# A change to a kernel

A Trainium2 kernel in Tile. Each change is traced through the code before it is run; then its result is given, and at the end why.

## The inputs

From the reference program:

~~~python
kernel_name = 'mk_sandwich_d1_jaxref_r4_2120cc'
_drawn_inputs = setup_inputs
def setup_inputs(seed: int=0):
    np.random.seed(seed)
    _w = jnp.asarray
    def _L0_attn_setup():
        import jax, jax.numpy as jnp
        import numpy as np
        DIM = 512
        HIDDEN = 1024
        BATCH = 4
        SEQ = 512
        key = jax.random.key(seed)
        ks = jax.random.split(key, 4)
        scale_in = 1.0 / np.sqrt(DIM)
        scale_out = 1.0 / np.sqrt(HIDDEN)
        return {'x': jax.random.normal(ks[0], (BATCH, SEQ, DIM), dtype=jnp.float32), 'W_in': jax.random.normal(ks[1], (HIDDEN, DIM), dtype=jnp.float32) * scale_in, 'b_in': jnp.zeros((HIDDEN,), dtype=jnp.float32), 'W_out': jax.random.normal(ks[2], (DIM, HIDDEN), dtype=jnp.float32) * scale_out, 'b_out': jnp.zeros((DIM,), dtype=jnp.float32), 'gamma': jnp.ones((HIDDEN,), dtype=jnp.float32), 'beta': jnp.zeros((HIDDEN,), dtype=jnp.float32)}
    _L0_attn_in = _L0_attn_setup()
    def _L0_ffn_setup():
        import jax, jax.numpy as jnp
        import numpy as np
        B, S, H, I = (1, 64, 512, 1536)
        def _quantized_matmul(x, w, scale):
            wq = w.astype(jnp.float8_e4m3fn).astype(x.dtype)
            y = jnp.einsum('bsi,io->bso', x, wq)
            return y * scale
        key = jax.random.key(seed)
        ks = jax.random.split(key, 7)
        return {'x': jax.random.normal(ks[0], (B, S, H), dtype=jnp.float32), 'gate_w': jax.random.normal(ks[1], (H, I), dtype=jnp.float32) * 0.02, 'up_w': jax.random.normal(ks[2], (H, I), dtype=jnp.float32) * 0.02, 'down_w': jax.random.normal(ks[3], (I, H), dtype=jnp.float32) * 0.02, 'gate_scale': jax.random.uniform(ks[4], (I,), dtype=jnp.float32, minval=0.5, maxval=1.5), 'up_scale': jax.random.uniform(ks[5], (I,), dtype=jnp.float32, minval=0.5, maxval=1.5), 'down_scale': jax.random.uniform(ks[6], (H,), dtype=jnp.float32, minval=0.5, maxval=1.5)}
    _L0_ffn_in = _L0_ffn_setup()
    _d = {'L0_attn_x': _L0_attn_in['x'], 'L0_attn_W_in': _L0_attn_in['W_in'], 'L0_attn_b_in': _L0_attn_in['b_in'], 'L0_attn_W_out': _L0_attn_in['W_out'], 'L0_attn_b_out': _L0_attn_in['b_out'], 'L0_attn_gamma': _L0_attn_in['gamma'], 'L0_attn_beta': _L0_attn_in['beta'], 'L0_ffn_gate_w': _L0_ffn_in['gate_w'], 'L0_ffn_up_w': _L0_ffn_in['up_w'], 'L0_ffn_down_w': _L0_ffn_in['down_w'], 'L0_ffn_gate_scale': _L0_ffn_in['gate_scale'], 'L0_ffn_up_scale': _L0_ffn_in['up_scale'], 'L0_ffn_down_scale': _L0_ffn_in['down_scale']}
    _x0 = _d['L0_attn_x']
    _d['L0_attn_x'] = jax.random.normal(jax.random.fold_in(jax.random.key(seed), 1), (2, 1024, 512), dtype=_x0.dtype)
    del _x0
    return _d
def setup_inputs(seed=0):
    import zlib
    import numpy as np
    out = dict(_drawn_inputs(seed))
    spreads = {'L0_attn_b_in': (0.0, 0.1),
     'L0_attn_b_out': (0.0, 0.1),
     'L0_attn_gamma': (1.0, 0.2),
     'L0_attn_beta': (0.0, 0.1)}
    factors = {}
    for name, (base, spread) in spreads.items():
        noise = np.random.default_rng([zlib.crc32(name.encode()), seed]).standard_normal(out[name].shape)
        drawn = base * np.exp(spread * noise) if base else spread * noise
        out[name] = jnp.asarray(drawn.astype(out[name].dtype))
    for name, factor in factors.items():
        out[name] = (out[name] * factor).astype(out[name].dtype)
    return out
~~~

## The kernel

This version passes the check below.

~~~python
from contextlib import ExitStack
from itertools import islice
import concourse.bass as bass
import concourse.tile as tile
from concourse import mybir
from concourse._compat import with_exitstack
from concourse.masks import make_identity
F32 = mybir.dt.float32
F32R = mybir.dt.float32r
F8 = mybir.dt.float8e4
I32 = mybir.dt.int32
AF = mybir.ActivationFunctionType
ALU = mybir.AluOpType
AX = mybir.AxisListType
PSUM = bass.MemoryType.PSUM
P = 128
EPS = 1e-5
EXP_MASK = 0x7F800000
HALF_BIT = 0x00400000
MAGIC_MIN = 1.5 * 2.0**14
F8_OVER = 1.58e33
G = 8
WARM = 80
@with_exitstack
def segmented(
    ctx: ExitStack,
    tc: tile.TileContext,
    x: bass.AP,
    w_in: bass.AP,
    w_out: bass.AP,
    per_hidden: bass.AP,
    per_ffn: bass.AP,
    b_out: bass.AP,
    down_scale: bass.AP,
    gate_w: bass.AP,
    up_w: bass.AP,
    down_w: bass.AP,
    out: bass.AP,
    flag: bass.AP,
    pool,
):
    nc = tc.nc
    B, S, D = x.shape
    H = w_in.shape[1]
    I = gate_w.shape[1]
    ND, NH, NI = D // P, H // P, I // P
    L = S // G
    GB = G * B
    WG = G - 1
    TT = P // GB
    K = 2 * TT
    N = K * GB
    NB = L // K
    def halved(k):
        return k < 2
    def tokens(t, i):
        k, j = divmod(i, 2)
        if halved(k):
            return t.rearrange("b (g s) d -> s (b g) d", g=G)[i * TT : (i + 1) * TT]
        return t[j].rearrange("(g s) d -> s g d", g=G)[k * K : (k + 1) * K]
    const = ctx.enter_context(tc.tile_pool(name="const", bufs=1))
    weights = ctx.enter_context(tc.tile_pool(name="weights", bufs=1))
    states = ctx.enter_context(tc.tile_pool(name="states", bufs=1))
    small = ctx.enter_context(tc.tile_pool(name="small", bufs=4))
    dram = ctx.enter_context(tc.tile_pool(name="dram", bufs=2, space=bass.MemoryType.DRAM))
    ps_t = ctx.enter_context(tc.tile_pool(name="ps_t", bufs=1, space=PSUM))
    ps_y = ctx.enter_context(tc.tile_pool(name="ps_y", bufs=2, space=PSUM))
    ps_d = ctx.enter_context(tc.tile_pool(name="ps_d", bufs=2, space=PSUM))
    ps_g = ctx.enter_context(tc.tile_pool(name="ps_g", bufs=3, space=PSUM))
    gate_sb = weights.tile([P, ND, I], F32R, name="gate_sb")
    up_sb = weights.tile([P, ND, I], F32R, name="up_sb")
    down_sb = weights.tile([P, NI, D], F32R, name="down_sb")
    wout_sb = weights.tile([P, NH, D], F32, name="wout_sb")
    const.tile([P, 8], F32, name="pad")
    hid = const.tile([P, 3, NH], F32, name="hid")
    ident = const.tile([P, P], F32, name="ident")
    mhalf = const.tile([P, 1], F32, name="mhalf")
    bias_u = const.tile([P, NH], F32, name="bias_u")
    coef = const.tile([P, NH, B, G], F32, name="coef")
    coefw = const.tile([P, NH, B, WG], F32, name="coefw")
    ones = const.tile([P, 1], F32, name="ones")
    idle = const.tile([P, N], mybir.dt.bfloat16, name="idle")
    ffs = const.tile([P, 2, NI], F32, name="ffs")
    bout_bc = const.tile([P, D], F32, name="bout_bc")
    dsc_bc = const.tile([P, D], F32, name="dsc_bc")
    W_PIECE = 768
    pieces = [
        t.rearrange("p c n -> p (c n)")[:, i : i + W_PIECE]
        for t in (gate_sb, up_sb, down_sb)
        for i in range(0, ND * I, W_PIECE)
    ]
    n_sums = len(pieces)
    sums = const.tile([P, n_sums], F32, name="sums")
    def constants():
        make_identity(nc, ident)
        nc.gpsimd.memset(mhalf, -0.5)
    def constants_hid():
        nc.vector.tensor_tensor(bias_u, hid[:, 0, :], hid[:, 1, :], ALU.add)
        for c in (coef, coefw):
            c = c.rearrange("p h b g -> p h (b g)")
            nc.vector.tensor_copy(c, hid[:, 2, :].unsqueeze(2).broadcast_to(c.shape))
    def stats(src):
        st = small.tile([P, nc.vector.BN_STATS_DIM], F32, tag="st", name="st")
        nc.vector.bn_stats(st, src)
        return mean_rstd(st)
    def mean_rstd(st):
        mv = small.tile([P, nc.vector.BN_AGGR_DIM], F32, tag="mv", name="mv", bufs=8)
        nc.vector.bn_aggr(mv, st)
        var = small.tile([P, 1], F32, tag="var", name="var")
        nc.gpsimd.tensor_scalar(var, mv[:, 1:2], EPS, 1.0, ALU.add, ALU.mult)
        rstd = small.tile([P, 1], F32, tag="rstd", name="rstd", bufs=8)
        nc.gpsimd.tensor_tensor(rstd, var, mhalf, ALU.pow)
        return mv[:, 0:1], rstd
    def transposed(pt, src):
        for dc in range(ND):
            nc.tensor.transpose(pt[:, dc, :], src[:, dc * P : (dc + 1) * P], ident)
    us = {}
    def at_step(k, t):
        return us[k][:, :, t] if halved(k) else us[k][:, :, :, t]
    def of_tile(i, hc):
        k, j = divmod(i, 2)
        if halved(k):
            return us[k][:, hc, j * TT : (j + 1) * TT].rearrange("p t b g -> p (t b g)")
        return us[k][:, hc, j].rearrange("p t g -> p (t g)")
    early = ExitStack()
    win_p = early.enter_context(tc.tile_pool(name="win_p", bufs=1))
    xp = early.enter_context(tc.tile_pool(name="xp", bufs=4))
    xw = early.enter_context(tc.tile_pool(name="xw", bufs=2))
    wst = early.enter_context(tc.tile_pool(name="wst", bufs=3))
    first = NB - WARM // K
    order = list(range(first, NB)) + list(range(first))
    held = {}
    win_sb = win_p.tile([P, ND, H], F32, name="win_sb")
    def load_x(n, j, queues=(nc.sync,)):
        i = 2 * order[n] + j
        x_t = held["x", n, j] = xp.tile([P, D], F32, tag="x", name=f"x_{i}")
        w = D // len(queues)
        for h, queue in enumerate(queues):
            at = slice(h * w, (h + 1) * w)
            queue.dma_start(out=x_t[:, at], in_=tokens(x, i)[:, :, at])
    def load_win(i):
        at = slice(i * H // 4, (i + 1) * H // 4)
        nc.sync.dma_start(out=win_sb[:, :, at], in_=w_in.rearrange("(c p) n -> p c n", p=P)[:, :, at])
    todo = []
    for dst, src in ((gate_sb, gate_w), (up_sb, up_w)):
        todo += [(dst, src, a, k, I // 3) for a in range(ND) for k in range(3)]
    todo += [(down_sb, down_w, a, 0, D) for a in range(NI)]
    n_quant = len(todo)
    def load_w(i):
        dst, src, a, k, w = todo[i]
        held["ws", i] = wst.tile([P, w], F32, tag="ws", name="ws")
        nc.sync.dma_start(out=held["ws", i], in_=src[a * P : (a + 1) * P, k * w : (k + 1) * w])
    def quant(i):
        q = held["q", i] = wst.tile([P, todo[i][4]], F8, tag="q", name="q")
        nc.scalar.activation(q, held["ws", i], AF.Copy, saturate=False)
    def expand(i, scalar=False):
        dst, _, a, k, w = todo[i]
        dst = dst[:, a, k * w : (k + 1) * w]
        if scalar:
            nc.scalar.copy(dst, held["q", i])
        else:
            nc.vector.tensor_copy(dst, held["q", i])
    HD = D // 2
    def stat(n, j, h):
        if h == 0:
            held["st", n, j] = small.tile([P, 2, nc.vector.BN_STATS_DIM], F32, tag="st2", name=f"st_{n}_{j}")
        st = held["st", n, j]
        nc.vector.bn_stats(st[:, h, :], held["x", n, j][:, h * HD : (h + 1) * HD])
        if h == 1:
            held["mr", n, j] = mean_rstd(st)
    def stat_x(n, j):
        held["mr", n, j] = stats(held["x", n, j])
    def norm(n, j, h):
        m, r = held["mr", n, j]
        xt = held["x", n, j][:, h * HD : (h + 1) * HD]
        nc.vector.tensor_scalar(xt, xt, m, r, ALU.subtract, ALU.mult)
    def trans_x(n, j):
        banks = ((ps_y, "py"), (ps_d, "pd"))
        if n == 0:
            pts = [pool.tile([P, ND // 2, P], F32, tag=tag, name=f"px_{n}_{j}_{tag}") for pool, tag in banks]
        else:
            pool, tag = banks[j]
            pt = pool.tile([P, ND, P], F32, tag=tag, name=f"px_{n}_{j}")
            pts = [pt[:, 0 : ND // 2], pt[:, ND // 2 : ND]]
        held["px", n, j] = pts
        for dc in range(ND):
            src = held["x", n, j][:, dc * P : (dc + 1) * P]
            nc.tensor.transpose(pts[2 * dc // ND][:, dc % (ND // 2), :], src, ident)
        if j == 0:
            held["xT", n] = [xw.tile([P, ND // 2, N], F32, tag=f"xT_{h}", name=f"xT_{n}_{h}") for h in range(2)]
    def copy_x(n, j, h, scalar=False):
        copy = nc.scalar.copy if scalar else nc.vector.tensor_copy
        copy(held["xT", n][h][:, :, j * P : (j + 1) * P], held["px", n, j][h])
    Q = 32
    PE_TURNS = 2
    def states_of(n):
        k = order[n]
        if k not in us:
            us[k] = states.tile([P, NH, K, B, G] if halved(k) else [P, NH, B, K, G], F32, name=f"us_{n}")
        return us[k]
    def norm_x(n, j):
        m, r = held["mr", n, j]
        xt = held["x", n, j]
        nc.vector.tensor_scalar(xt, xt, m, r, ALU.subtract, ALU.mult)
    def turn_x(n, j):
        room = states_of(n).rearrange("p a b c d -> p (a b c d)")[:, 0 : 2 * D]
        squares = held["sq", n] = room.rearrange("p (a c n) -> p a c n", a=P // Q, c=ND)
        nc.vector.transpose(
            squares[:, :, :, j * Q : (j + 1) * Q].rearrange("p a c n -> p c a n"),
            held["x", n, j].rearrange("p (c a n) -> p c a n", c=ND, a=P // Q),
        )
    def put_x(n):
        d = held["xd", n] = dram.tile([P // Q, Q, P // Q, 2 * P], F32, tag="xd", name=f"xd_{n}")
        for t in range(P // Q):
            nc.sync.dma_start(
                out=d[:, :, t].rearrange("a q x -> q a x"),
                in_=held["sq", n][t * Q : (t + 1) * Q].rearrange("q a c n -> q a (c n)"),
            )
    def get_x(n):
        held["xT", n] = []
        for h in range(2):
            xT = xw.tile([P, P // Q, ND // 2, 2 * Q], F32, tag=f"xT_{h}", name=f"xT_{n}_{h}")
            nc.sync.dma_start(
                out=xT.rearrange("p t c n -> p t (c n)"),
                in_=held["xd", n][:, :, :, h * P : (h + 1) * P].rearrange("a q t x -> (a q) t x"),
            )
            held["xT", n].append(xT)
    def mm_u(n, hc):
        states_of(n)
        pu = held["u", n, hc] = ps_g.tile([P, 2, N], F32, tag="pg", name=f"pu_{n}_{hc}")
        for dc in range(ND):
            if n < PE_TURNS:
                dst, rhs = pu[:, 0, :], held["xT", n][2 * dc // ND][:, dc % (ND // 2), :]
            else:
                dst, rhs = pu[:, 0, :].rearrange("p (t m) -> p t m", t=P // Q), held["xT", n][2 * dc // ND][:, :, dc % (ND // 2), :]
            nc.tensor.matmul(
                dst,
                lhsT=win_sb[:, dc, hc * P : (hc + 1) * P],
                rhs=rhs,
                start=(dc == 0),
                stop=(dc == ND - 1),
            )
    def evac_u(n, hc):
        dst, src = us[order[n]][:, hc].rearrange("p a b g -> p (a b g)"), held["u", n, hc][:, 0, :]
        if n >= PE_TURNS:
            dst = dst.rearrange("p (j t n) -> p t j n", j=2, n=Q)
            src = src.rearrange("p (t j n) -> p t j n", j=2, n=Q)
        nc.scalar.activation(dst, src, AF.Identity, bias=bias_u[:, hc : hc + 1])
    run = {"state": None}
    kept = []
    s0 = const.tile([P, NH, B, G], F32, name="s0")
    nc.gpsimd.memset(s0[:, :, :, 0], 0.0)
    def warm_step(k, t, last):
        z = small.tile([P, NH, B, WG], F32, tag="zw", name=f"zw_{k}_{t}", bufs=2)
        u = at_step(k, t)[:, :, :, 0:WG]
        if run["state"] is None:
            z = u
        else:
            nc.vector.tensor_tensor(z, coefw, run["state"], ALU.mult)
            nc.vector.tensor_tensor(z, z, u, ALU.add)
        s = small.tile([P, NH, B, WG], F32, tag="sw", name=f"sw_{k}_{t}", bufs=2)
        nc.scalar.activation(s, z, AF.Tanh)
        run["state"] = s
        if last:
            nc.vector.tensor_copy(s0[:, :, :, 1:G], s)
            run["state"] = s0
    def main_step(k, t):
        z = small.tile([P, NH, B, G], F32, tag="z", name=f"z_{k}_{t}", bufs=2)
        nc.vector.tensor_tensor(z, coef, run["state"], ALU.mult)
        u = run["state"] = at_step(k, t)
        nc.vector.tensor_tensor(z, z, u, ALU.add)
        nc.scalar.activation(u, z, AF.Tanh)
    def step(n, t):
        if n < WARM // K:
            warm_step(order[n], t, n == WARM // K - 1 and t == K - 1)
        else:
            main_step(order[n], t)
    both = (nc.sync, nc.scalar)
    load_x(0, 0, both)
    load_x(0, 1, both)
    nc.scalar.dma_start(out=hid, in_=per_hidden)
    nc.sync.dma_start(out=ffs, in_=per_ffn)
    load_win(0)
    load_win(1)
    load_x(1, 0)
    load_x(1, 1)
    load_win(2)
    load_win(3)
    load_x(2, 0)
    load_x(2, 1)
    for i in range(3):
        load_w(i)
    nc.vector.memset(idle, 0.0)
    nc.vector.memset(ones, 1.0)
    nc.scalar.activation(small.tile([P, 1], F32, tag="warm", name="warm", bufs=1), ones, AF.Silu)
    constants()
    for j in range(2):
        for h in range(2):
            stat(0, j, h)
    pi = ps_t.tile([P, ND, P], F32, tag="pt", name="pi")
    def busy(n):
        for _ in range(n):
            nc.tensor.matmul(pi[:, 0:2, :], lhsT=idle[:, 0:P], rhs=idle, start=True, stop=True)
    busy(26)
    for j in range(2):
        for h in range(2):
            norm(0, j, h)
        trans_x(0, j)
        busy(6 - 2 * j)
    for j in range(2):
        copy_x(0, j, 0, scalar=True)
        copy_x(0, j, 1)
    constants_hid()
    for j in range(2):
        for h in range(2):
            stat(1, j, h)
    for hc in range(NH):
        mm_u(0, hc)
        if hc in (4, 5):
            trans_x(1, hc - 4)
        if hc == 0:
            for j in range(2):
                for h in range(2):
                    norm(1, j, h)
        if hc in (5, 6):
            for h in range(2):
                copy_x(1, hc - 5, h)
        if hc == 6:
            for j in range(2):
                stat_x(2, j)
        evac_u(0, hc)
        if hc in (4, 5, 6):
            quant(hc - 4)
            expand(hc - 4)
            load_w(hc - 1)
    load_x(3, 0)
    load_x(3, 1)
    nc.sync.dma_start(out=bout_bc, in_=b_out.partition_broadcast(P))
    nc.sync.dma_start(out=dsc_bc, in_=down_scale.partition_broadcast(P))
    R = 14
    events = []
    def at(place, f, *a, **k):
        events.append((place, len(events), lambda: f(*a, **k)))
    n_steps = (WARM // K + 2) * K
    ahead = (NB - 1) * R
    for i in range(ahead):
        at(i * 16 / R, step, *divmod(i, K))
    qi = 3
    for n in range(NB - 1):
        mine = []
        for t in range(16):
            p = 16 * n + t
            if t % 2 == 0:
                at(p, mm_u, n + 1, t // 2)
            if t % 2 == 1:
                at(p, evac_u, n + 1, t // 2)
            if t in (0, 2, 4, 8, 12) and qi < n_quant and (t < 12 or n < 5):
                at(p, quant, qi)
                mine.append(qi)
                if qi + 3 < n_quant:
                    at(p, load_w, qi + 3)
                qi += 1
            if t in (4, 5, 6, 11) and mine:
                at(p, expand, mine.pop(0))
            if t == 14 and mine:
                at(p, expand, mine.pop(0), scalar=True)
            if n + 2 < NB:
                if t < 4:
                    at(p, turn_x if t % 2 else norm_x, n + 2, t // 2)
                if t == 3:
                    at(p, put_x, n + 2)
                if t == 7:
                    at(p, get_x, n + 2)
            if n + 3 < NB and t in (12, 14):
                at(p, stat_x, n + 3, (t - 12) // 2)
            if n + 4 < NB and t in (10, 11):
                at(p, load_x, n + 4, t - 10)
            if n in (1, 2, 3, 4) and t == 9:
                c = slice((n - 1) * NH // 4, n * NH // 4)
                at(p, nc.sync.dma_start, out=wout_sb[:, c], in_=w_out.rearrange("(c p) d -> p c d", p=P)[:, c])
        assert not mine
    for _, _, f in sorted(events, key=lambda e: e[:2]):
        f()
    assert qi == n_quant
    early.close()
    late = ctx.enter_context(ExitStack())
    late.enter_context(tc.tile_pool(name="shift", bufs=1)).tile([P, 48], F32, name="shift")
    hw = late.enter_context(tc.tile_pool(name="hw", bufs=2))
    yw = late.enter_context(tc.tile_pool(name="yw", bufs=2))
    fw = late.enter_context(tc.tile_pool(name="fw", bufs=2))
    own_x = ExitStack()
    xr = own_x.enter_context(tc.tile_pool(name="xr", bufs=4))
    def load_r(i):
        k, j = divmod(i, 2)
        if k < 2:
            held["x", i] = xr.tile([P, D], F32, tag="xr", name=f"xr_{i}")
        else:
            held["x", i] = us[k - 1].rearrange("p a b c d -> p (a b c d)")[:, j * D : (j + 1) * D]
        nc.sync.dma_start(out=held["x", i], in_=tokens(x, i))
    def mm_y(i, part=range(NH)):
        if part[0] == 0:
            held["py", i] = ps_y.tile([P, D], F32, tag="py", name=f"py_{i}")
        for hc in part:
            nc.tensor.matmul(
                held["py", i],
                lhsT=of_tile(i, hc),
                rhs=wout_sb[:, hc, :],
                start=(hc == 0),
                stop=(hc == NH - 1),
            )
    def y_in(i):
        y = held["y", i] = yw.tile([P, D], F32, tag="y", name=f"y_{i}", bufs=1)
        nc.vector.tensor_tensor(y, held["py", i], bout_bc, ALU.add)
        held["ymr", i] = stats(y)
    def y_resid(i):
        m, r = held["ymr", i]
        x1 = held["x", i]
        nc.vector.scalar_tensor_tensor(x1, held["y", i], r, x1, ALU.mult, ALU.add)
        c = held["c", i] = small.tile([P, 1], F32, tag="c", name=f"c_{i}", bufs=8)
        nc.gpsimd.tensor_tensor(c, m, r, ALU.mult)
        held["xmr", i] = stats(x1)
    def y_norm(i):
        m, r = held["xmr", i]
        h = held["h", i] = yw.tile([P, D], F32, tag="h", name=f"h_{i}")
        nc.vector.tensor_scalar(h, held["x", i], m, r, ALU.subtract, ALU.mult)
    def trans_h(i):
        pool, tag = (ps_d, "pd") if i == 1 else (ps_t, "pt")
        pt = held["ph", i] = pool.tile([P, ND, P], F32, tag=tag, name=f"ph_{i}")
        transposed(pt, held["h", i])
    def turn_h(i):
        j = i % 2
        room = us[0].rearrange("p a b c d -> p (a b c d)").rearrange("p (m a c n) -> p m a c n", m=2, a=P // Q, c=ND)
        squares, held["hr"] = room[:, 0], room[:, 1]
        nc.vector.transpose(
            squares[:, :, :, j * Q : (j + 1) * Q].rearrange("p a c n -> p c a n"),
            held["h", i].rearrange("p (c a n) -> p c a n", c=ND, a=P // Q),
        )
        if j == 1:
            for a in range(P // Q):
                for t in range(P // Q):
                    nc.sync.dma_start(
                        out=held["hr"][a * Q : (a + 1) * Q, t], in_=squares[t * Q : (t + 1) * Q, a]
                    )
    def split_h(i):
        k, j = i // 2, i % 2
        if j == 0:
            held["hT", k] = hw.tile([P, ND, N], F32R, tag="hT", name=f"hT_{k}")
            held["hL", k] = hw.tile([P, ND, N], F32R, tag="hL", name=f"hL_{k}")
        hT, hL = (held[a, k][:, :, j * P : (j + 1) * P] for a in ("hT", "hL"))
        if k == 0:
            src = held["ph", i]
        else:
            hT, hL = (t.rearrange("p c (t n) -> p t c n", n=Q) for t in (hT, hL))
            src = held["hr"][:, :, :, j * Q : (j + 1) * Q]
        nc.scalar.copy(hT, src)
        nc.vector.tensor_tensor(hL, src, hT.bitcast(F32), ALU.subtract)
    def mm_g(i):
        k, fc = divmod(i, NI)
        pg = held["g", i] = ps_g.tile([P, 2, N], F32, tag="pg", name=f"pg_{i}")
        for n, w in enumerate((gate_sb, up_sb)):
            for dc in range(ND):
                for part in ("hT", "hL"):
                    nc.tensor.matmul(
                        pg[:, n, :],
                        lhsT=w[:, dc, fc * P : (fc + 1) * P],
                        rhs=held[part, k][:, dc, :],
                        start=(dc == 0 and part == "hT"),
                        stop=(dc == ND - 1 and part == "hL"),
                    )
    last = NB * NI - 1
    LATE = 8
    def kept_f(i, part):
        n = i - (last - 1 - LATE)
        if not 0 <= n < LATE:
            return None
        if n == 0 and part == 0:
            own_x.close()
            kf = late.enter_context(tc.tile_pool(name="kf", bufs=1))
            held["kf"] = [
                hw.tile([P, ND, N], F32R, tag="hT", name="kf_0"),
                hw.tile([P, ND, N], F32R, tag="hL", name="kf_1"),
                kf.tile([P, ND, N], F32R, tag="kf_2", name="kf_2"),
                kf.tile([P, ND, N], F32R, tag="kf_3", name="kf_3"),
            ]
        return held["kf"][2 * (n // ND) + part][:, n % ND, :]
    def gate(i, at=slice(0, N)):
        if at.start == 0:
            held["gate", i] = fw.tile([P, N], F32, tag="gate", name=f"gate_{i}")
        g = held["gate", i][:, at]
        nc.scalar.activation(g, held["g", i][:, 0, at], AF.Silu, scale=ffs[:, 0, i % NI : i % NI + 1])
    def f_in(i, at=slice(0, N)):
        if at.start == 0:
            held["f", i] = fw.tile([P, N], F32, tag="f", name=f"f_{i}")
            held["fH", i] = kept_f(i, 0) or fw.tile([P, N], F32R, tag="fH", name=f"fH_{i}")
        f, g = held["f", i][:, at], held["gate", i][:, at]
        nc.vector.scalar_tensor_tensor(
            f, held["g", i][:, 1, at], ffs[:, 1, i % NI : i % NI + 1], g, ALU.mult, ALU.mult
        )
        nc.scalar.copy(held["fH", i][:, at], f)
    def f_low(i, at=slice(0, N)):
        if at.start == 0:
            held["fL", i] = kept_f(i, 1) or fw.tile([P, N], F32R, tag="fL", name=f"fL_{i}")
        nc.vector.tensor_tensor(
            held["fL", i][:, at], held["f", i][:, at], held["fH", i][:, at].bitcast(F32), ALU.subtract
        )
    def down(i, j, halves=None):
        k, fc = divmod(i, NI)
        if 2 * k + j == 2 * NB - 1:
            if fc == 0:
                held["d", k, 0] = ps_d.tile([P, D], F32, tag="pd", name=f"pd_{k}_{j}")
                held["d", k, 1] = ps_y.tile([P, D], F32, tag="py", name=f"pe_{k}_{j}")
            at = [slice(h * HD, (h + 1) * HD) for h in (halves or range(2))]
            dst = [held["d", k, h][:, 0:HD] for h in (halves or range(2))]
        else:
            if fc == 0:
                held["d", 2 * k + j] = ps_d.tile([P, D], F32, tag="pd", name=f"pd_{k}_{j}")
            at, dst = [slice(0, D)], [held["d", 2 * k + j]]
        for part in ("fH", "fL"):
            for o, c in zip(dst, at):
                nc.tensor.matmul(
                    o,
                    lhsT=held[part, i][:, j * P : (j + 1) * P],
                    rhs=down_sb[:, fc, c],
                    start=(fc == 0 and part == "fH"),
                    stop=(fc == NI - 1 and part == "fL"),
                )
    def o_in(i):
        o = held["o", i] = pool.tile([P, D], F32, tag="o", name=f"o_{i}", bufs=2)
        nc.vector.tensor_tensor(o, held["d", i], dsc_bc, ALU.mult)
    def o_stat(i):
        held["omr", i] = stats(held["o", i])
    def o_out(i):
        m, r = held["omr", i]
        o = held["o", i]
        c = small.tile([P, 1], F32, tag="cc", name=f"cc_{i}")
        nc.vector.scalar_tensor_tensor(c, m, r, held["c", i], ALU.mult, ALU.add)
        nc.vector.scalar_tensor_tensor(o, o, r, held["x", i], ALU.mult, ALU.add)
        nc.vector.tensor_scalar(o, o, c, None, ALU.subtract)
        nc.sync.dma_start(out=tokens(out, i), in_=o)
    def check_piece(n):
        junk = fw.tile([P, W_PIECE], F8, tag="junk", name=f"junk_{n}", bufs=1)
        nc.scalar.activation(
            junk, pieces[n].bitcast(F32), AF.Copy, accum_out=sums[:, n : n + 1], saturate=False
        )
    def verdict():
        bad = small.tile([P, NH, B, WG], F32, tag="bad", name="bad", bufs=1)
        nc.vector.tensor_tensor(bad, at_step(NB - 1, K - 1)[:, :, :, 0:WG], s0[:, :, :, 1:G], ALU.not_equal)
        bad2 = small.tile([P, 2], F32, tag="bad2", name="bad2", bufs=1)
        nc.vector.tensor_reduce(bad2[:, 0:1], bad.rearrange("p h b g -> p (h b g)"), AX.X, ALU.max)
        off = small.tile([P, n_sums], F32, tag="off", name="off", bufs=1)
        nc.vector.tensor_scalar(off, sums, 0.0, 0.0, ALU.mult, ALU.not_equal)
        nc.vector.tensor_reduce(bad2[:, 1:2], off, AX.X, ALU.max)
        pf = ps_t.tile([P, ND, P], F32, tag="pt", name="pf")
        nc.tensor.matmul(pf[0:1, 0, 0:2], lhsT=ones, rhs=bad2, start=True, stop=True)
        n = small.tile([1, 1], F32, tag="n", name="n", bufs=1)
        nc.vector.tensor_reduce(n, pf[0:1, 0, 0:2], AX.X, ALU.add)
        nc.vector.tensor_copy(flag, n)
    for i in range(4):
        load_r(i)
    for i in range(2):
        mm_y(i)
    for i in range(ahead, n_steps):
        step(*divmod(i, K))
        if i == n_steps - TT:
            mm_y(2)
            y_in(0)
        if i == n_steps - 6:
            y_resid(0)
        if i == n_steps - 3:
            y_in(1)
        if i == n_steps - 2:
            y_norm(0)
    trans_h(0)
    y_resid(1)
    y_in(2)
    y_norm(1)
    split_h(0)
    mm_y(3, range(3))
    trans_h(1)
    mm_y(3, range(3, NH))
    split_h(1)
    y_resid(2)
    STEPS = (4, 3, 0, 0, 0, 2, 2, 2, 2, 1, 0, 0)
    STEPS_0 = (4, 1, 0, 1, 1, 2, 1, 2, 2, 1, 0, 1)
    for i in range(last + 1):
        k, fc = divmod(i, NI)
        more = k + 1 < NB
        steps = iter(())
        if k + 2 < NB:
            plan = STEPS if k else STEPS_0
            t0 = sum(plan[:fc])
            steps = iter(range(t0, t0 + plan[fc]))
        A, B_ = 2 * k + 2, 2 * k + 3
        def go(n):
            for t in islice(steps, n):
                main_step(k + 2, t)
        if i <= last:
            mm_g(i)
        if i >= 2:
            for j in range(2 if i - 2 < last - 1 - LATE else 1):
                down(i - 2, j)
        if more and k and fc < 2:
            mm_y(A + fc)
        live = i >= 1
        if live:
            gate(i - 1)
            f_in(i - 1)
        if more and fc == 2:
            y_norm(A)
        elif more and fc == 3:
            turn_h(A)
        elif more and fc == 4:
            y_norm(B_)
        elif more and fc == 10:
            pass
        else:
            go(1)
        if live:
            f_low(i - 1)
        if more and fc == 1 and k:
            y_in(A)
            go(1)
        ends = [2 * k - 2, 2 * k - 1] if k else []
        if fc == 1 and k:
            for j in ends:
                o_in(j)
            go(1)
        if k and fc == (1 if more else 2):
            for j in ends:
                o_stat(j)
            go(1)
        if more and fc == 1 and k:
            y_resid(A)
        for j in ends:
            if fc == (1 if more else 3 + j % 2):
                o_out(j)
                go(1)
        if more and fc == 2:
            y_in(B_)
        if more and fc == 3:
            y_resid(B_)
        if more and fc == 4:
            go(1 if k == 0 else 0)
            turn_h(B_)
        if more and fc == 10:
            split_h(A)
            split_h(B_)
        if not more and fc in (6, 7):
            x1 = held["x", 2 * k + fc - 6]
            nc.vector.tensor_scalar(x1, x1, held["c", 2 * k + fc - 6], None, ALU.subtract)
        go(K)
        if k + 2 < NB and fc == 8:
            for j in range(2):
                load_r(2 * k + 4 + j)
        if k + 2 < NB and fc in (3, 6, 9, 11):
            check_piece(4 * k + (3, 6, 9, 11).index(fc))
        if k + 2 == NB and fc == 7:
            verdict()
            others = [e for e in mybir.ALL_ENGINES if e != mybir.EngineType.PE]
            redo = nc.values_load(flag[0:1, 0:1], engines=others, min_val=0, max_val=2 * P)
    A, B_ = 2 * NB - 2, 2 * NB - 1
    halves = [slice(j * P, (j + 1) * P) for j in range(2)]
    down(last - 1, 0)
    for n in range(2):
        down(last - 1 - LATE + n, 1)
    for at in halves:
        gate(last, at)
    for at in halves:
        f_in(last, at)
    for at in halves:
        f_low(last, at)
    down(last, 0)
    for h in range(2):
        for i in range(last - 1 - LATE + 2, last + 1):
            down(i, 1, (h,))
    o_in(A)
    o_stat(A)
    m, r = held["omr", A]
    oA = held["o", A]
    nc.scalar.activation(oA, oA, AF.Identity, bias=m, scale=-1.0)
    oB = held["o", B_] = pool.tile([P, D], F32, tag="o", name="o_last", bufs=2)
    st = small.tile([P, 2, nc.vector.BN_STATS_DIM], F32, tag="st2", name="st_last")
    cols = [slice(h * HD, (h + 1) * HD) for h in range(2)]
    for h, at in enumerate(cols):
        nc.vector.tensor_tensor(oB[:, at], held["d", NB - 1, h][:, 0:HD], dsc_bc[:, at], ALU.mult)
        nc.vector.bn_stats(st[:, h, :], oB[:, at])
        if h == 0:
            nc.vector.scalar_tensor_tensor(oA, oA, r, held["x", A], ALU.mult, ALU.subtract, reverse1=True)
            kept.append((nc.sync, tokens(out, A), oA))
    m, r = mean_rstd(st)
    nc.vector.tensor_scalar(oB, oB, m, None, ALU.subtract)
    for at, queue in zip(cols, (nc.sync, nc.scalar)):
        nc.vector.scalar_tensor_tensor(oB[:, at], oB[:, at], r, held["x", B_][:, at], ALU.mult, ALU.add)
        kept.append((queue, tokens(out, B_)[:, :, at], oB[:, at]))
    late = nc.values_load(flag[0:1, 0:1], engines=[mybir.EngineType.PE], min_val=0, max_val=2 * P)
    redo = bass.RuntimeValue.of_register_unchecked(bass.RegisterHandles(redo.val.handles + late.val.handles))
    return redo, kept
def rnn_then_quantized_glu(tc: tile.TileContext, *args):
    nc = tc.nc
    with tc.tile_pool(name="verdict", bufs=1) as pool:
        flag = pool.tile([1, 1], I32, name="flag")
        with tc.manual_schedule():
            redo, kept = segmented(tc, *args, flag, pool)
        with tc.If(redo > 0, preferred_fallthrough_block=True) as branch:
            sequential(tc, *args)
        with branch.Else():
            for queue, dst, o in kept:
                queue.dma_start(out=dst, in_=o)
@with_exitstack
def sequential(
    ctx: ExitStack,
    tc: tile.TileContext,
    x: bass.AP,
    w_in: bass.AP,
    w_out: bass.AP,
    per_hidden: bass.AP,
    per_ffn: bass.AP,
    b_out: bass.AP,
    down_scale: bass.AP,
    gate_w: bass.AP,
    up_w: bass.AP,
    down_w: bass.AP,
    out: bass.AP,
):
    nc = tc.nc
    B, S, D = x.shape
    H = w_in.shape[1]
    I = gate_w.shape[1]
    ND, NH, NI = D // P, H // P, I // P
    T = P
    NCHUNK = S // T
    J = NH * B
    N = B * T
    const = ctx.enter_context(tc.tile_pool(name="g_const", bufs=1))
    weights = ctx.enter_context(tc.tile_pool(name="g_weights", bufs=1))
    xpool = ctx.enter_context(tc.tile_pool(name="g_xpool", bufs=3))
    seqp = ctx.enter_context(tc.tile_pool(name="g_seqp", bufs=2))
    work = ctx.enter_context(tc.tile_pool(name="g_work", bufs=2))
    small = ctx.enter_context(tc.tile_pool(name="g_small", bufs=4))
    fpool = ctx.enter_context(tc.tile_pool(name="g_fpool", bufs=NI + 4))
    ps_t = ctx.enter_context(tc.tile_pool(name="g_ps_t", bufs=1, space=PSUM))
    ps_u = ctx.enter_context(tc.tile_pool(name="g_ps_u", bufs=2, space=PSUM))
    ps_y = ctx.enter_context(tc.tile_pool(name="g_ps_y", bufs=2, space=PSUM))
    ps_g = ctx.enter_context(tc.tile_pool(name="g_ps_g", bufs=3, space=PSUM))
    x_tiles = {}
    def load_x(c):
        xt = xpool.tile([P, B, D], F32, tag="x", name=f"x_{c}")
        nc.sync.dma_start(out=xt, in_=x[:, c * T : (c + 1) * T, :].rearrange("b p d -> p b d"))
        x_tiles[c] = xt
    load_x(0)
    hid = const.tile([P, 3, NH], F32, name="hid")
    nc.sync.dma_start(out=hid, in_=per_hidden)
    win_sb = weights.tile([P, ND, H], F32, name="win_sb")
    for dc in range(ND):
        nc.sync.dma_start(out=win_sb[:, dc, :], in_=w_in[dc * P : (dc + 1) * P, :])
    load_x(1)
    gate_sb = weights.tile([P, ND, I], F32, name="gate_sb")
    up_sb = weights.tile([P, ND, I], F32, name="up_sb")
    down_sb = weights.tile([P, NI, D], F32, name="down_sb")
    wout_sb = weights.tile([P, NH, D], F32, name="wout_sb")
    for dst, src in ((gate_sb, gate_w), (up_sb, up_w)):
        for dc in range(ND):
            nc.sync.dma_start(out=dst[:, dc, :], in_=src[dc * P : (dc + 1) * P, :])
    for g in range(NI // 4):
        nc.sync.dma_start(
            out=down_sb[:, 4 * g : 4 * g + 4, :],
            in_=down_w[4 * g * P : (4 * g + 4) * P, :].rearrange("(c p) d -> p c d", p=P),
        )
    nc.sync.dma_start(out=wout_sb, in_=w_out.rearrange("(c p) d -> p c d", p=P))
    ffs = const.tile([P, 2, NI], F32, name="ffs")
    nc.sync.dma_start(out=ffs, in_=per_ffn)
    bout_bc = const.tile([P, D], F32, name="bout_bc")
    nc.sync.dma_start(out=bout_bc, in_=b_out.partition_broadcast(P))
    dsc_bc = const.tile([P, D], F32, name="dsc_bc")
    nc.sync.dma_start(out=dsc_bc, in_=down_scale.partition_broadcast(P))
    ident = const.tile([P, P], F32, name="ident")
    make_identity(nc, ident)
    mhalf = const.tile([P, 1], F32, name="mhalf")
    nc.vector.memset(mhalf, -0.5)
    bias_u = const.tile([P, NH], F32, name="bias_u")
    nc.vector.tensor_tensor(bias_u, hid[:, 0, :], hid[:, 1, :], ALU.add)
    coef = const.tile([P, NH, B, 2], F32, name="coef")
    nc.vector.memset(coef, 0.0)
    for b in range(B):
        nc.vector.tensor_copy(coef[:, :, b, 1], hid[:, 2, :])
    coef2 = coef.rearrange("p h b k -> p (h b k)")
    def stats(src):
        st = small.tile([P, nc.vector.BN_STATS_DIM], F32, tag="st", name="st")
        nc.vector.bn_stats(st, src)
        mv = small.tile([P, nc.vector.BN_AGGR_DIM], F32, tag="mv", name="mv", bufs=6)
        nc.vector.bn_aggr(mv, st)
        var = small.tile([P, 1], F32, tag="var", name="var")
        nc.gpsimd.tensor_scalar(var, mv[:, 1:2], EPS, None, ALU.add)
        rstd = small.tile([P, 1], F32, tag="rstd", name="rstd", bufs=6)
        nc.gpsimd.tensor_tensor(rstd, var, mhalf, ALU.pow)
        return mv, rstd
    def normed(dst, src, mv_rstd):
        mv, rstd = mv_rstd
        nc.vector.tensor_scalar(dst, src, mv[:, 0:1], rstd, ALU.subtract, ALU.mult)
    def transposed(dst, src, b):
        pt = ps_t.tile([P, ND, P], F32, tag="pt", name="pt")
        for dc in range(ND):
            nc.tensor.transpose(pt[:, dc, :], src[:, dc * P : (dc + 1) * P], ident)
        nc.scalar.copy(dst[:, :, b * P : (b + 1) * P], pt)
    def quantize_units(w):
        flat = w.rearrange("p c n -> p (c n)")
        units = []
        for s in range(0, flat.shape[1], 512):
            ws = flat[:, s : s + 512]
            def unit(ws=ws):
                m = work.tile([P, 512], F32, tag="qm", name="qm")
                t = work.tile([P, 512], F32, tag="qt", name="qt")
                nc.scalar.activation(t, ws, AF.Copy, scale=2.0**20)
                nc.vector.tensor_scalar(
                    m.bitcast(I32), t.bitcast(I32), EXP_MASK, HALF_BIT, ALU.bitwise_and, ALU.bitwise_or
                )
                nc.vector.scalar_tensor_tensor(t, m, MAGIC_MIN, ws, ALU.max, ALU.add)
                nc.vector.scalar_tensor_tensor(m, m, MAGIC_MIN, t, ALU.max, ALU.subtract)
                nc.vector.scalar_tensor_tensor(t, m, F8_OVER, m, ALU.mult, ALU.mult)
                nc.vector.scalar_tensor_tensor(ws, t, 0.0, m, ALU.mult, ALU.subtract)
            units.append(unit)
        return units
    pairs = {}
    def pre_units(c):
        xt = x_tiles[c]
        held = {}
        def first():
            held["xT"] = work.tile([P, ND, N], F32, tag="xT", name=f"xT_{c}")
            pairs[c] = seqp.tile([P, T + 1, J, 2], F32, tag="pairs", name=f"pairs_{c}")
        def stat(b):
            held["s", b] = stats(xt[:, b, :])
        def norm(b):
            held["n", b] = work.tile([P, D], F32, tag="xn", name=f"xn_{c}_{b}")
            normed(held["n", b], xt[:, b, :], held["s", b])
        def trans(b):
            transposed(held["xT"], held["n", b], b)
        def mm(hc):
            pu = held["u", hc] = ps_u.tile([P, N], F32, tag="pu", name=f"pu_{c}_{hc}")
            for dc in range(ND):
                nc.tensor.matmul(
                    pu,
                    lhsT=win_sb[:, dc, hc * P : (hc + 1) * P],
                    rhs=held["xT"][:, dc, :],
                    start=(dc == 0),
                    stop=(dc == ND - 1),
                )
        def evac(hc):
            nc.scalar.activation(
                pairs[c][:, 0:T, hc * B : (hc + 1) * B, 1].rearrange("p t b -> p b t"),
                held["u", hc].rearrange("p (b t) -> p b t", b=B),
                AF.Identity,
                bias=bias_u[:, hc : hc + 1],
            )
        def step(hc):
            if hc < NH:
                mm(hc)
            if hc >= 1:
                evac(hc - 1)
        units = [first]
        units += [lambda b=b: stat(b) for b in range(B)]
        units += [lambda b=b: norm(b) for b in range(B)]
        units += [lambda b=b: trans(b) for b in range(B)]
        units += [lambda hc=hc: step(hc) for hc in range(NH + 1)]
        return units
    def y_units(c):
        xt = x_tiles[c]
        held = {}
        def mm(b):
            py = held["p", b] = ps_y.tile([P, D], F32, tag="py", name=f"py_{c}_{b}")
            for hc in range(NH):
                nc.tensor.matmul(
                    py,
                    lhsT=pairs[c][:, 1 : T + 1, hc * B + b, 0],
                    rhs=wout_sb[:, hc, :],
                    start=(hc == 0),
                    stop=(hc == NH - 1),
                )
        def evac(b):
            y = held["y", b] = work.tile([P, D], F32, tag="y", name=f"y_{c}_{b}")
            nc.vector.tensor_tensor(y, held["p", b], bout_bc, ALU.add)
            held["s", b] = stats(y)
        def resid(b):
            y = held["y", b]
            normed(y, y, held["s", b])
            nc.vector.tensor_tensor(xt[:, b, :], xt[:, b, :], y, ALU.add)
        return (
            [lambda b=b: mm(b) for b in range(B)]
            + [lambda b=b: evac(b) for b in range(B)]
            + [lambda b=b: resid(b) for b in range(B)]
        )
    def ffn_units(c):
        x1 = x_tiles[c]
        held = {}
        def first():
            held["hT"] = work.tile([P, ND, N], F32, tag="xT", name=f"hT_{c}")
        def stat(b):
            held["s", b] = stats(x1[:, b, :])
        def norm(b):
            held["n", b] = work.tile([P, D], F32, tag="xn", name=f"h_{c}_{b}")
            normed(held["n", b], x1[:, b, :], held["s", b])
        def trans(b):
            transposed(held["hT"], held["n", b], b)
        def mm(fc):
            pg = held["g", fc] = ps_g.tile([P, 2, N], F32, tag="pg", name=f"pg_{c}_{fc}")
            for k, w in enumerate((gate_sb, up_sb)):
                for dc in range(ND):
                    nc.tensor.matmul(
                        pg[:, k, :],
                        lhsT=w[:, dc, fc * P : (fc + 1) * P],
                        rhs=held["hT"][:, dc, :],
                        start=(dc == 0),
                        stop=(dc == ND - 1),
                    )
        def evac(fc):
            pg = held["g", fc]
            g = work.tile([P, N], F32, tag="gate", name=f"gate_{c}_{fc}")
            nc.scalar.activation(g, pg[:, 0, :], AF.Silu, scale=ffs[:, 0, fc : fc + 1])
            f = held["f", fc] = fpool.tile([P, N], F32, tag="f", name=f"f_{c}_{fc}")
            nc.vector.scalar_tensor_tensor(f, pg[:, 1, :], ffs[:, 1, fc : fc + 1], g, ALU.mult, ALU.mult)
        def step(fc):
            if fc < NI:
                mm(fc)
            if fc >= 1:
                evac(fc - 1)
        def down(b):
            pd = held["d", b] = ps_y.tile([P, D], F32, tag="py", name=f"pd_{c}_{b}")
            for fc in range(NI):
                nc.tensor.matmul(
                    pd,
                    lhsT=held["f", fc][:, b * P : (b + 1) * P],
                    rhs=down_sb[:, fc, :],
                    start=(fc == 0),
                    stop=(fc == NI - 1),
                )
        def devac(b):
            o = held["o", b] = work.tile([P, D], F32, tag="o", name=f"o_{c}_{b}")
            nc.vector.tensor_tensor(o, held["d", b], dsc_bc, ALU.mult)
            held["t", b] = stats(o)
        def fin(b):
            o = held["o", b]
            normed(o, o, held["t", b])
            nc.vector.tensor_tensor(o, o, x1[:, b, :], ALU.add)
            nc.sync.dma_start(out=out[b, c * T : (c + 1) * T, :], in_=o)
        units = [first]
        for f, n in ((stat, B), (norm, B), (trans, B), (step, NI + 1), (down, B), (devac, B), (fin, B)):
            units += [lambda f=f, i=i: f(i) for i in range(n)]
        return units
    for unit in pre_units(0):
        unit()
    nc.vector.memset(pairs[0][:, 0, :, 0], 0.0)
    for c in range(NCHUNK):
        units = []
        if c == 0:
            units += quantize_units(gate_sb) + quantize_units(up_sb)
        if c >= 1:
            units += y_units(c - 1)
        if c + 1 < NCHUNK:
            units += pre_units(c + 1)
        if c == 0:
            units += quantize_units(down_sb)
        if c >= 1:
            units += ffn_units(c - 1)
        if 1 <= c and c + 2 < NCHUNK:
            units.append(lambda c=c: load_x(c + 2))
        if c == 0 and NCHUNK > 2:
            load_x(2)
        done = 0
        for t in range(T):
            z = small.tile([P, J, 2], F32, tag="z", name=f"z_{c}_{t}")
            nc.vector.tensor_tensor_scan(
                z.rearrange("p j k -> p (j k)"),
                coef2,
                pairs[c][:, t, :, :].rearrange("p j k -> p (j k)"),
                0.0,
                ALU.mult,
                ALU.add,
            )
            if t == T - 1 and c + 1 < NCHUNK:
                for unit in units[done:]:
                    unit()
                done = len(units)
                nc.scalar.activation(pairs[c + 1][:, 0, :, 0], z[:, :, 1], AF.Tanh)
            nc.scalar.activation(pairs[c][:, t + 1, :, 0], z[:, :, 1], AF.Tanh)
            upto = (t + 1) * len(units) // T
            for unit in units[done:upto]:
                unit()
            done = max(done, upto)
    for unit in y_units(NCHUNK - 1) + ffn_units(NCHUNK - 1):
        unit()
def kernel(**inputs):
    import numpy as np
    import concourse.bacc as bacc
    from concourse.bass_utils import run_bass_kernel_spmd
    a = {k[3:]: np.asarray(v) for k, v in inputs.items()}
    def columns(*names):
        return np.ascontiguousarray(np.stack([a[n].reshape(-1, P).T for n in names], axis=1))
    laid = {
        "x": np.ascontiguousarray(a["attn_x"]),
        "w_in": np.ascontiguousarray(a["attn_W_in"].T),
        "w_out": np.ascontiguousarray(a["attn_W_out"].T),
        "per_hidden": columns("attn_b_in", "attn_beta", "attn_gamma"),
        "per_ffn": columns("ffn_gate_scale", "ffn_up_scale"),
        "b_out": np.ascontiguousarray(a["attn_b_out"]),
        "down_scale": np.ascontiguousarray(a["ffn_down_scale"]),
        "gate_w": np.ascontiguousarray(a["ffn_gate_w"]),
        "up_w": np.ascontiguousarray(a["ffn_up_w"]),
        "down_w": np.ascontiguousarray(a["ffn_down_w"]),
    }
    nc = bacc.Bacc("TRN2", target_bir_lowering=False, num_devices=1)
    args = [
        nc.dram_tensor(f"in_{n}_dram", v.shape, mybir.dt.from_np(v.dtype), kind="ExternalInput").ap()
        for n, v in laid.items()
    ]
    args.append(nc.dram_tensor("out_dram", laid["x"].shape, F32, kind="ExternalOutput").ap())
    with tile.TileContext(nc) as tc:
        rnn_then_quantized_glu(tc, *args)
    r = run_bass_kernel_spmd(nc, [{f"in_{n}_dram": v for n, v in laid.items()}], core_ids=[0])
    return r.results[0]["out_dram"]
~~~

## The check

Each version is built for the chip and then run in the instruction-level simulator with its race detector on. The run must end, and the outputs must be finite and agree with the reference within bounds. A version can fail by a data race, a semaphore race, a deadlock, NaN or inf, wrong values, a read of memory that it has not written, or a refusal by the build. The simulator fills memory that was never written with NaN and refuses most reads of bytes that still belong to an earlier tile. Tile gives a tile its slot at its first write; tiles of one tag take their slots in the order in which the code first writes them, while other ready work may be reordered; a deadlock over slots is found when the kernel is built.

## Change 1, to the kernel above

~~~diff
--- before.py
+++ after.py
@@ -20,7 +20,7 @@
 MAGIC_MIN = 1.5 * 2.0**14
 F8_OVER = 1.58e33
 G = 8
-WARM = 80
+WARM = 64
 @with_exitstack
 def segmented(
     ctx: ExitStack,
@@ -337,7 +337,7 @@
     load_x(3, 1)
     nc.sync.dma_start(out=bout_bc, in_=b_out.partition_broadcast(P))
     nc.sync.dma_start(out=dsc_bc, in_=down_scale.partition_broadcast(P))
-    R = 14
+    R = 12
     events = []
     def at(place, f, *a, **k):
         events.append((place, len(events), lambda: f(*a, **k)))
~~~

### Trace

1. Hunk 1 sets `WARM` from 80 to 64. It touches `first`, `order`, the warm/main split in `step`, `n_steps`, which state tiles `us[k]` are produced at which turn, and `s0`'s writing step. Hunk 2 sets `R` from 14 to 12. It touches `ahead`, the places of the step events, and the range of the step loop after `early.close()`.

2. Constants. B=2, S=1024, D=512 give L=128, GB=16, TT=8, K=16, N=256, NB=8. `WARM // K` goes from 5 to 4. `first` = 4, so `order` = [4,5,6,7,0,1,2,3]. `n_steps` = 6·16 = 96 and `ahead` = 7·12 = 84, formerly 112 and 98.

3. Does the warm/main split hit the right blocks? `step(n, t)` warms n=0..3, which are blocks 4..7, the last 64 tokens of every segment. Step 63 (n=3, t=15) meets `n == WARM // K - 1 and t == K - 1` and copies into `s0[:, :, :, 1:G]`; column 0 has its memset. Steps 64..79 are main on `order[4]` = 0 and 80..95 on `order[5]` = 1. The later loop runs `main_step(k + 2, t)` for blocks 2..7. Each block gets main steps once, in order 0..7.

4. Are blocks 2 to 7 still raw input when main reaches them? `warm_step` writes only `z`, `s` and `s0`; in its first trip `z = u` is only read. Blocks 2 and 3 are n=6 and n=7, evacuated by place 111, before the FFN loop that steps them.

5. Does any step run before its `evac_u`? Step i sits at i·16/12. Block n opens at 21.33n; its evacuations sit at 16(n-1)+1 .. 16n-1. First: n=0 is evacuated before the events. n=1: 21.33 against 15. n=4 (step 64): 85.33 against 63. n=5 (step 80): 106.67 against 79. The last event step, 83, is at 110.67. The slower pace increases the margin.

6. Layouts. Blocks 0 and 1 are halved and now come at n=4 and 5, both at or above `PE_TURNS`, as n=5 and 6 were. `states_of(n)` chooses the shape by k, and both shapes flatten to 2048 elements, so the `turn_x` room of 1024 fits. `evac_u` flattens to `(a b g)` and splits 256 columns as j=2, t=4, n=32, correct for either shape. Turns 0 and 1 are blocks 4 and 5, unhalved, with `tokens` of 16·8 rows each per batch.

7. Is the scratch in a state tile free when `turn_x` uses it? It is the tile of turn n+2 itself, whose first step and evacuation come later; the `put_x` DMA reads it before `mm_u` needs `xT`. No earlier warm state lives there, since warm states are in `sw` and `s0`.

8. Tail loop, i = 84..95: trips start at `divmod(84, 16)` = (5, 4) and end at (5, 15). `mm_y(0)` and `mm_y(1)` before it read block 0, finished at step 79. Triggers: `n_steps - TT` = 88, then 90, 93, 94, all in range. `mm_y(2)` reads block 1, t=0..7, steps 80..87: done. With `ps_y` at two slots, `py_2` needs `py_0` read by `y_in(0)`, the next line; that DVE work does not depend on `mm_y(2)`, so PE waits without a cycle.

9. Pool release: does any step use `early` pools? Steps touch `small`, `const` and `states` only. `zw`, `sw` and `z` rotate in two slots, each read by the following step. Load, quantise and `mm_u` events are generated from n and t, not from R, so `qi` still reaches `n_quant`. No SBUF allocation size changes.

10. Are 64 warm steps enough? `verdict` compares `at_step(NB - 1, K - 1)` exactly with `s0`; a mismatch makes `redo > 0` and runs `sequential`, which recomputes every output from the inputs. The recurrence tanh(gamma·s+u) with u near unit variance contracts by roughly e^-0.9 per step, near e^-58 over 64, well under the fp32 spacing. Even a failure to merge leads to the recomputation. `us[7]` is intact then, because `load_r` overwrites at most `us[6]`.

11. Weighing: no step, index or slot goes wrong. The riskiest access is step 64's read of `s0` and block 0, closed by `n == WARM // K - 1` at step 63 and evacuation by place 63. Slow merging would cost time, not values. The forecast is a pass.

Verdict before the run: it passes the check (chance of passing: 93 in 100).

### Result

The version passed the check. It also gave the right result on a Trainium2 chip.

## Why change 1 passed

A near version read memory that it had not written, or went out of bounds:

~~~text
RuntimeError: Attempt to read data for sbuf tensor us_1_361 (id: 73) accessed memory that's partially uninitialized
~~~

From that version to this one:

~~~diff
--- before.py
+++ after.py
@@ -21,5 +21,5 @@
 F8_OVER = 1.58e33
 G = 8
-WARM = 72
+WARM = 64
 @with_exitstack
 def segmented(
@@ -128,7 +128,5 @@
     xw = early.enter_context(tc.tile_pool(name="xw", bufs=2))
     wst = early.enter_context(tc.tile_pool(name="wst", bufs=3))
-    W_BLOCKS = -(-WARM // K)
-    SKIP = W_BLOCKS * K - WARM
-    first = NB - W_BLOCKS
+    first = NB - WARM // K
     order = list(range(first, NB)) + list(range(first))
     held = {}
@@ -274,6 +272,6 @@
         nc.scalar.activation(u, z, AF.Tanh)
     def step(n, t):
-        if n < W_BLOCKS:
-            warm_step(order[n], t, n == W_BLOCKS - 1 and t == K - 1)
+        if n < WARM // K:
+            warm_step(order[n], t, n == WARM // K - 1 and t == K - 1)
         else:
             main_step(order[n], t)
@@ -340,12 +338,12 @@
     nc.sync.dma_start(out=bout_bc, in_=b_out.partition_broadcast(P))
     nc.sync.dma_start(out=dsc_bc, in_=down_scale.partition_broadcast(P))
-    R = 13
+    R = 12
     events = []
     def at(place, f, *a, **k):
         events.append((place, len(events), lambda: f(*a, **k)))
-    n_steps = WARM + 2 * K
+    n_steps = (WARM // K + 2) * K
     ahead = (NB - 1) * R
     for i in range(ahead):
-        at(i * 16 / R, step, *divmod(i + SKIP, K))
+        at(i * 16 / R, step, *divmod(i, K))
     qi = 3
     for n in range(NB - 1):
@@ -563,5 +561,5 @@
         mm_y(i)
     for i in range(ahead, n_steps):
-        step(*divmod(i + SKIP, K))
+        step(*divmod(i, K))
         if i == n_steps - TT:
             mm_y(2)
~~~

It could most easily have broken where a turn's first step reads all eight `hc` columns of its state tile before the last `evac_u`. The deciding rule is in the code: `at(p, evac_u, n + 1, t // 2)` fills turn n by place 16n-1, while `at(i * 16 / R, step, *divmod(i, K))` opens turn n at 256n/12 = 21.33n. The tightest case is turn 1: step 16 at 21.33, against the last evacuation at 15. `warm_step` on turn 1 therefore finds the tile complete, and later margins only grow.

The near version shows what that protects. `WARM = 72` gave `SKIP` = 8, and `divmod(i + SKIP, K)` opened turn 1 at i = 8 while the place stayed `i * 16 / R` = 9.85 with `R = 13`. Columns 0 to 4 are evacuated at places 1 to 9, columns 5 to 7 only at 11, 13 and 15. The read met a part-written `us_1`, named from `f"us_{n}"` with n = 1, as the message says. Turn 2 was early too: i = 24 at 29.54, against 31. With 64 a multiple of `K`, no offset exists.

The trace in hindsight. Step 5 decided it, comparing 21.33 with 15 for turn 1. Step 11 ranks step 64 as riskiest, though its margin (85.33 against 63) is far wider than turn 1's. Step 9 is false in "`zw`, `sw` and `z` rotate in two slots, each read by the following step": only `sw` is carried over; `zw` and `z` are read by the `Tanh` of their own step, and main state lives in `us`. Step 10's "roughly e^-0.9 per step" is an estimate; the pass does not show whether `redo` stayed 0, but `sequential` covers the other case. The result settles step 8's slot order; it settles step 6's layouts only if `redo` stayed 0, since `sequential` would otherwise have rewritten the outputs.

To carry over. When the warm length or rate of a recurrence interleaved by computed places changes, compare each block's first read place with the place of its last producing write, above all for the first blocks and for any offset added to the step index but not to its place.
